# A change to a kernel

A Trainium2 kernel in raw Bass. Each change is traced through the code before it is run; then its result is given, and at the end why.

## The inputs

The reference program's inputs, by name, type and shape:

~~~text
x: float32 [32, 128, 128]
ctx_1024: float32 [32, 128, 128]
mask_BxS2_bf1: bool [32, 128]
mask_BxS_ik0: int32 [32, 128]
L0_xattn_Wq: float32 [128, 128]
L0_xattn_bq: float32 [128]
L0_xattn_Wk: float32 [128, 128]
L0_xattn_bk: float32 [128]
L0_xattn_Wv: float32 [128, 128]
L0_xattn_bv: float32 [128]
L0_xattn_Wo: float32 [128, 128]
L0_xattn_bo: float32 [128]
L0_ffn_w_gate: float32 [128, 8]
L0_ffn_w1: float32 [8, 128, 512]
L0_ffn_w2: float32 [8, 512, 128]
L1_xattn_Wq: float32 [128, 1024]
L1_xattn_Wkv: float32 [128, 2048]
L1_xattn_Wout: float32 [1024, 128]
L1_xattn_bout: float32 [128]
L1_ffn_w1: float32 [128, 512]
L1_ffn_b1: float32 [512]
L1_ffn_w2: float32 [512, 128]
L1_ffn_b2: float32 [128]
~~~

## The kernel

This version passes the check below. Parts that the changes do not touch are left out, as marked.

~~~python
import concourse.bass as bass
from concourse import mybir
from contextlib import ExitStack
FP32 = mybir.dt.float32
FP32R = mybir.dt.float32r
BF16 = mybir.dt.bfloat16
U8 = mybir.dt.uint8
U32 = mybir.dt.uint32
I32 = mybir.dt.int32
ALU = mybir.AluOpType
ACT = mybir.ActivationFunctionType
AXX = mybir.AxisListType.X
NB = 32
P = 128
NH = 16
G = 4
NU = NH // G
DH0 = P // NH
# ... lines 19 to 22 left out
HC = 4
REPS = 4
TILE = 2 * P
REGION = NB * P + TILE
MAX_TILES = 2 * NB * P // TILE + NE
EPS = 1e-5
FILL0 = 1e8
FILL1 = 1e6
def bf16_parts(value):
    import numpy as np
    parts, rest = [], np.float32(value)
    for _ in range(3):
        bits = np.array([rest], np.float32).view(np.uint32)
        part = ((bits + 0x7FFF + ((bits >> 16) & 1)) & 0xFFFF0000).astype(np.uint32).view(np.float32)[0]
        parts.append(float(part))
        rest = np.float32(rest - part)
    return parts
def over_steps(engine, step, first, last, ahead, behind=2):
    loop_start = (behind + 1) // 2
    loop_end = (NB - 1 - ahead) // 2
    for n in range(first, 2 * loop_start):
        step(n, n % 2)
    with engine.Fori(loop_start, loop_end) as i:
        step(i * 2, 0)
        step(i * 2 + 1, 1)
    for n in range(2 * loop_end, last + 1):
        step(n, n % 2)
def exists(m):
    return not isinstance(m, int) or 0 <= m < NB
# ... lines 52 to 55 left out
def wait(engine, semaphore, value):
    if isinstance(value, int) and value <= 0:
        return
    engine.wait_ge(semaphore, value)
def build(nc, x, ctx_in, mask_keys, mask_queries, wq0, bq0, wk0, bk0, wv0, bv0, wo0, bo0,
          gate_w, moe_w1, moe_w2, wq1, wkv1, wout1, bout1, ffn_w1, ffn_b1, ffn_w2, ffn_b2, out, c_dram, xs, ys):
    ctx = ExitStack()
    with ctx:
        def sb(name, shape, dt=FP32):
            return ctx.enter_context(nc.sbuf_tensor(name, shape, dt))
        def sem(name):
            return ctx.enter_context(nc.semaphore(name))
        ctx.enter_context(nc.allow_non_contiguous_dma(reason="small bias and weight layouts"))
        bank = [ctx.enter_context(nc.psum_tensor(f"bank{i}", [P, 512], FP32)) for i in range(8)]
        S_BANK, T_BANK = bank[0:2], bank[2:4]
# ... lines 71 to 73 left out
        one1 = sb("one1", [1, 1])
# ... lines 75 to 78 left out
        region = sb("region", [P, NE])
        upper = sb("upper", [P, P], BF16)
        onesb = sb("onesb", [P, P], BF16)
# ... lines 82 to 93 stand in the diff
        mk_bc = sb("mk_bc", [P, NB * P], U8)
        mk3 = sb("mk3", [3, NB * P], U8)
        mk_rows = sb("mk_rows", [P, NB * P], BF16)
# ... lines 97 to 104 left out
        A = sb("A", [P, NH, P])
# ... lines 106 to 117 left out
        XN = sb("XN", [P, 2, P])
        CX = sb("CX", [P, 2, P])
        XCT = sb("XCT", [P, 2, 2, P])
# ... lines 121 to 127 stand in the diff
        V1 = wide[:, 0:2 * PAIRS, :].rearrange("p (a k) s -> p a (k s)", a=2).rearrange("p a (h d) -> p a h d", h=NH)
        OT = wide[:, 2 * PAIRS:, :].rearrange("p (a k) s -> p a k s", a=2)
        OT0 = sb("OT0", [P, 2, P])
# ... lines 131 to 134 left out
        PR = sb("PR", [P, NU, G * P])
        PT = sb("PT", [P, 2, G * P])
        XND = sb("XND", [P, P])
        XDT = sb("XDT", [P, P])
        H = sb("H", [P, 2, HC, P])
# ... lines 140 to 161 left out
        XL, XT, YB = (PR[:, k, 0:TILE].rearrange("p (h s) -> p h s", h=2) for k in range(3))
        gidx = sb("gidx", [P, 2, 2], U32)
        GY = QF[:, 0, :, :].rearrange("p (a i) s -> p a i s", a=2)
        acc = QF[:, 1, 0:2, :]
        ld_setup, ld_w0, ld_w1, ld_ffn, ld_x = (sem(s) for s in ("ld_setup", "ld_w0", "ld_w1", "ld_ffn", "ld_x"))
        const_ready, pool_self, dve_self = (sem(s) for s in ("const_ready", "pool_self", "dve_self"))
        set_pe, set_copy, rows_moved, bd_zeroed = (sem(s) for s in ("set_pe", "set_copy", "rows_moved", "bd_zeroed"))
# ... lines 169 to 171 left out
        def wait_apart(engine, *counts):
            counts = [(s, v if isinstance(v, int) else engine.to_reg(v)) for s, v in counts]
            engine.wait_ge(const_ready, 1)
            for s, v in counts:
                wait(engine, s, v)
# ... lines 177 to 183 stand in the diff
        b = names("b", "xl tr xt h0 h1 hr0 hr1 y0 y1 yc0 yc1 st")
        mix = names("mix", "idx g0 g1 first done")
        d = names("d", "stat var veps rstd xn tr xct h hr y x")
# ... lines 187 to 189 left out
        def norm_dve_stats(dve, s, prev_x, m, p):
            if prev_x is not None:
                wait(dve, prev_x, m + 1)
            nc.vector.bn_stats(stats[:, p, :], X[:, m, :]).then_inc(s["stat"], 1)
            wait_apart(dve, (s["stat"], m + 1), (s["rstd"], m - 1))
            nc.vector.bn_aggr(mv[:, p, :], stats[:, p, :]).then_inc(s["var"], 1)
        def norm_pool(pool, s, m, p):
            p = 2 if s is d or s is rt else p
            wait_apart(pool, (s["var"], m + 1))
            nc.gpsimd.tensor_scalar(veps[:, p, :], mv[:, p, 1:2], EPS, None, ALU.add).then_inc(s["veps"], 1)
            wait(pool, s["veps"], m + 1)
            wait(pool, s["xn"], m if s is d or s is rt else m - 1)
            nc.gpsimd.tensor_tensor(rstd[:, p, :], veps[:, p, :], expo[:], ALU.pow).then_inc(s["rstd"], 1)
        def norm_dve_apply(dve, s, m, p):
            wait(dve, s["rstd"], m + 1)
            wait(dve, s["tr"], m - 1)
            nc.vector.tensor_scalar(XN[:, p, :], X[:, m, :], mv[:, p, 0:1], rstd[:, p, :],
                                    ALU.subtract, ALU.mult).then_inc(s["xn"], 1)
        def norm_alone_stats(dve, s, prev, m):
            wait_apart(dve, (prev, m + 1))
            nc.vector.bn_stats(stats[:, 2, :], X[:, bass.ds(m, 1), :].rearrange("p o d -> p (o d)")).then_inc(s["stat"], 1)
            wait_apart(dve, (s["stat"], m + 1), (s["rstd"], m))
            nc.vector.bn_aggr(mv[:, 2, :], stats[:, 2, :]).then_inc(s["var"], 1)
        def norm_alone_apply(dve, s, m):
# ... lines 214 to 217 left out
            nc.vector.tensor_scalar(XND[:], X[:, bass.ds(m, 1), :].rearrange("p o d -> p (o d)"), mv[:, 2, 0:1],
                                    rstd[:, 2, :], ALU.subtract, ALU.mult).then_inc(s["xn"], 1)
        def load_ctx(sp, s, m, p):
            wait(sp, s["tr"], m - 1)
            sp.dma_start(CX[:, p, :], ctx_in[m]).then_inc(s[f"ctx{p}"], 16)
        def scale_pool(pool, s, m, p, g):
            wait(pool, s["rd"], NU * m + g + 1)
            unit = PR[:, g, :].rearrange("p (j k) -> p j k", j=G)
            nc.gpsimd.tensor_tensor(unit, unit, rden[:, p, G * g:G * g + G].unsqueeze(2).broadcast_to([P, G, P]),
                                    ALU.mult).then_inc(s["nm"], 1)
        def diagonal(p):
            first = VZ[:, p, :, 0:DH0]
            (row, (step, count), inner) = first.ap
# ... lines 231 to 236 stand in the diff
                    for k in range(NU)]
        @block.sync
        def _(sp):
            for src, i in ((wq0, 0), (wk0, 1), (wv0, 2), (wo0, 3)):
                sp.dma_start(nat0[:, i, :], src).then_inc(ld_w0, 16)
            sp.dma_start(mq_i[:], mask_queries).then_inc(ld_setup, 16)
            sp.dma_start(mk_bc[:], flat_mask.partition_broadcast(P)).then_inc(ld_setup, 16)
# ... lines 244 to 254 stand in the diff
            sp.wait_ge(parts_ready, 1)
# ... lines 256 to 273 stand in the diff
            sp.wait_ge(rows_zeroed, 2)
            sp.dma_start(c_rows[0:3, :].rearrange("r (b s) -> r b s", b=NB), c_dram.rearrange("b r s -> r b s")).then_inc(c_loaded, 16)
            sp.wait_ge(rt["tiles"], 1)
            starts = [sp.value_load(tile_start[0:1, e:e + 1], min_val=0, max_val=MAX_TILES) for e in range(NE + 1)]
            for e in range(NE):
                fill = sp.value_load(fill_row[0:1, e:e + 1], min_val=e * REGION, max_val=e * REGION + NB * P)
                sp.dma_start(xs[bass.ds(fill, TILE), :].rearrange("(k p) d -> p k d", p=P),
                             zero[:].unsqueeze(1).broadcast_to([P, 2, P])).then_inc(rt["zeroed"], 16)
# ... lines 282 to 284 left out
            for e in range(NE):
                shift = sp.value_load(row_shift[0:1, e:e + 1], min_val=0, max_val=e * REGION)
                with sp.Fori(starts[e], starts[e + 1]) as t:
                    row = nc.s_assert_within(t * TILE + shift, e * REGION, e * REGION + NB * P)
                    wait_apart(sp, (b["tr"], t))
                    sp.dma_start(XL, xs[bass.ds(row, TILE), :].rearrange("(p h) d -> p h d", h=2)).then_inc(b["xl"], 16)
# ... lines 291 to 294 left out
            def step1(n, p):
                if exists(n + 2):
                    load_ctx(sp, c, n + 2, p)
# ... lines 298 to 300 left out
            over_steps(sp, step1, -2, NB + 1, 3)
# ... lines 302 to 304 left out
        def _(pool):
# ... lines 306 to 310 left out
            nc.gpsimd.iota(iota_e[:], [[1, NE]], base=0, channel_multiplier=0, allow_small_or_imprecise_dtypes=True)
            nc.gpsimd.iota(iota_t[:], [[TILE, NB - 1]], base=TILE, channel_multiplier=0, allow_small_or_imprecise_dtypes=True)
            nc.gpsimd.memset(onesb[:], 1.0)
            nc.gpsimd.memset(upper[:], 1.0).then_inc(pool_self, 1)
            nc.gpsimd.memset(zero[:], 0.0)
# ... lines 316 to 328 stand in the diff
            nc.gpsimd.affine_select(out=upper[:], in_=upper[:], compare_op=ALU.is_gt, fill=0.0, base=0,
                                    pattern=[[1, P]], channel_multiplier=-1).then_inc(pool_self, 1)
            nc.gpsimd.affine_select(out=ident[:], in_=ident[:], compare_op=ALU.not_equal, fill=1.0, base=0,
                                    pattern=[[-1, P]], channel_multiplier=1).then_inc(pool_self, 1)
            pool.wait_ge(pool_self, 6)
            nc.gpsimd.memset(one1[:], 1.0).then_inc(const_ready, 1)
            nc.gpsimd.memset(KBD[:].rearrange("p a g j s -> p (a g j s)").bitcast(FP32), 0.0).then_inc(bd_zeroed, 1)
            nc.gpsimd.memset(mk_rows[:], 0.0).then_inc(rows_zeroed, 1)
            nc.gpsimd.memset(c_rows[:], 0.0).then_inc(rows_zeroed, 1)
            def step0(n, p):
                if exists(n - 1):
                    wait_apart(pool, (a["rd"], n), (a["rt"], n - 1))
                    nc.gpsimd.tensor_copy(RB[:].rearrange("p (h d) -> p h d", h=NH),
# ... lines 342 to 349 stand in the diff
                        nc.gpsimd.indirect_dma_start(xs, bass.IndirectOffsetOnAxis(scat_idx[:, p, k - 1:k], 0), XK[:, p, :],
                                                     None).then_inc(rt[f"sc{p}"], 16)
# ... lines 352 to 358 stand in the diff
            with pool.Fori(0, total) as t:
                wait_apart(pool, (b["yc0"], t + 1), (b["yc1"], t + 1))
                pool.dma_start(ys[bass.ds(t * TILE, TILE), :].rearrange("(p h) d -> p h d", h=2), YB).then_inc(b["st"], 16)
            pool.wait_ge(rt["final"], 1)
            wait_apart(pool, (b["st"], total * 16))
            def step1(n, p):
                for k, (m, r, g) in enumerate(scaled_units(n, p)):
                    if exists(m):
                        scale_pool(pool, c, m, r, g)
                    if k == 0 and exists(n - 2):
                        norm_pool(pool, d, n - 2, p)
                    if k == 1 and exists(n + 2):
                        norm_pool(pool, c, n + 2, p)
                    if k == 2 and exists(n + 3):
                        g = n + 3
                        wait_apart(pool, (mix["done"], g - 1))
                        nc.gpsimd.tensor_copy(gidx[:, 1 - p, :].unsqueeze(2), slot[:, :, bass.ds(g, 1)]).then_inc(mix["idx"], 1)
                        wait_apart(pool, (mix["idx"], g + 1))
                        for i in range(2):
                            nc.gpsimd.indirect_dma_start(GY[:, 1 - p, i, :], None, ys,
                                                         bass.IndirectOffsetOnAxis(gidx[:, 1 - p, i:i + 1], 0)).then_inc(mix[f"g{1 - p}"], 16)
            over_steps(pool, step1, -3, NB + 1, 3)
        @block.scalar
        def _(act):
            for t, src in ((nat1[:, 0, :], wq1), (nat1[:, 1, :], wkv1[:, 0:INNER]), (wv1[:], wkv1[:, INNER:]),
                           (gw[:], gate_w), (wout[:], wout1.rearrange("(c p) d -> p c d", p=P))):
                act.dma_start(t, src).then_inc(ld_w1, 16)
            for t, src in ((w1[:], moe_w1.rearrange("e d h -> d e h")),
                           (w2[:], moe_w2.rearrange("e (c p) d -> p e c d", p=P)), (f1[:], ffn_w1),
                           (f2[:], ffn_w2.rearrange("(c p) d -> p c d", p=P)), (fb1[:], ffn_b1.rearrange("(c p) -> p c", p=P))):
                act.dma_start(t, src).then_inc(ld_ffn, 16)
            def read_xct(s, m, p, both, free_sem, free_count):
                M_BANK = M2_BANK if s is a else bank[7]
                act.wait_ge(s["tr"], m + 1)
                wait(act, free_sem, free_count)
                k = 2 if both else 1
                nc.scalar.activation(XCT[:, p, 0:k, :], M_BANK[:, 0:k * P].rearrange("p (k s) -> p k s", k=k),
                                     ACT.Copy).then_inc(s["xct"], 1)
            def exponentials(s, m, p, g):
                wait_apart(act, (s["mx"], NU * m + g + 1), (s["t"], NU * (m - 1) + g + 1))
                for j in range(G):
                    h = G * g + j
                    last = nc.scalar.activation(PR[:, g, j * P:(j + 1) * P], S_BANK[g % 2][:, j * P:(j + 1) * P], ACT.Exp,
                                                bias=nmx[:, p, h:h + 1], accum_out=den[:, p, h:h + 1])
                last.then_inc(s["e"], 1)
            def read_PT(s, m, g):
                act.wait_ge(s["t"], NU * m + g + 1)
# ... lines 406 to 429 stand in the diff
                    nc.scalar.activation(OT0[:, q, :], bank[6][:, 0:P], ACT.Copy).then_inc(a["oT"], 1)
                if exists(n):
# ... lines 432 to 435 left out
                if exists(m):
                    act.wait_ge(a["v0"], m + 1)
# ... lines 438 to 444 stand in the diff
            total = act.value_load(tile_start[0:1, NE:NE + 1], min_val=NE, max_val=MAX_TILES)
            with act.Fori(0, total) as t:
# ... lines 447 to 450 left out
            def step1(n, p):
                q, m = 1 - p, n + 1
                def read_v(half):
                    act.wait_ge(c["v"], 2 * m + half + 1)
                    wait(act, c["pv"], NU * (m - 1))
                    nc.scalar.activation(V1[:, q, 8 * half:8 * half + 8, :], bank[4][:].rearrange("p (h d) -> p h d", h=8),
                                         ACT.Copy).then_inc(c["vc"], 1)
                def read_heads(half):
                    act.wait_ge(c["pv"], NU * (n - 1) + 2 * half + 2)
                    wait(act, c["o"], n - 2)
                    nc.scalar.activation(OT[:, q, 4 * half:4 * half + 4, :].rearrange("p c s -> p (c s)"), bank[5 + half][:],
                                         ACT.Copy).then_inc(c["oT"], 1)
# ... lines 463 to 484 left out
            over_steps(act, step1, -2, NB + 1, 3)
        @block.vector
        def _(dve):
            chain = [0]
            def link(ins):
                chain[0] += 1
# ... lines 491 to 502 stand in the diff
            for t in range(2 * PAIRS // 4):
                dve.wait_ge(set_pe, 3 + t)
                i, k = t // 2, 4 * (t % 2)
                nc.vector.tensor_copy(qkT[:, i, k:k + 4, :].rearrange("p c s -> p (c s)"), bank[2 + t % 2][:]).then_inc(set_copy, 1)
            for g in range(NU):
                dve.wait_ge(set_pe, 7 + g)
                even_odd = A[:, 8 * (g // 2):8 * (g // 2) + 8, :].rearrange("p (j o) s -> p o j s", o=2)
                nc.vector.tensor_scalar(even_odd[:, g % 2], bank[2 + g % 2][:].rearrange("p (j s) -> p j s", j=G),
                                        float(DH1) ** -0.5, None, ALU.mult).then_inc(set_copy, 1)
# ... lines 512 to 518 stand in the diff
            nc.vector.tensor_tensor(brow_b[:, :, 2, :], brow_f[:, 0:4, 1, :], brow_b[:, :, 1, :],
                                    ALU.subtract).then_inc(parts_ready, 1)
            link(nc.vector.tensor_scalar(mq_f[:, 0, :], mq_i[:], -1.0, 1.0, ALU.mult, ALU.add))
            link(nc.vector.tensor_scalar(mq_f[:, 1, :], mq_f[:, 0, :], -FILL1, None, ALU.mult))
            link(nc.vector.tensor_copy(mq_b[:, 0, :], mq_f[:, 1, :]))
            link(nc.vector.tensor_tensor(mq_f[:, 2, :], mq_f[:, 1, :], mq_b[:, 0, :], ALU.subtract))
# ... lines 525 to 534 stand in the diff
                nc.vector.tensor_reduce(nmx[:, p, G * g:G * g + G], S_BANK[g % 2][:].rearrange("p (j k) -> p j k", j=G),
                                        AXX, ALU.max, negate=True).then_inc(s["mx"], 1)
            def sums_reciprocal(s, m, p, g):
                dve.wait_ge(s["e"], NU * m + g + 1)
                nc.vector.reciprocal(rden[:, p, G * g:G * g + G], den[:, p, G * g:G * g + G]).then_inc(s["rd"], 1)
            def read_PT(s, m, g):
                dve.wait_ge(s["t"], NU * m + g + 1)
# ... lines 542 to 548 stand in the diff
                    dve.wait_ge(a["e"], NU * n)
                    nc.vector.reciprocal(rden[:, q, :], den[:, q, :]).then_inc(a["rd"], 1)
                if exists(n - 1):
                    read_PT(a, n - 1, 2)
                if exists(n - 4):
                    dve.wait_ge(rt["cnt"], n - 3)
                    nc.vector.tensor_tensor(place[:], M_BANK[:, 0:NE], next_row[:], ALU.add).then_inc(rt["place"], 1)
                    wait(dve, rt["place"], n - 3)
                    nc.vector.tensor_tensor(next_row[:], M_BANK[:, NE:2 * NE], next_row[:], ALU.add).then_inc(rt["next"], 1)
                    nc.vector.tensor_tensor(picked[:], hot1[:], place[:].unsqueeze(1).broadcast_to([P, 2, NE]),
# ... lines 559 to 583 stand in the diff
                    dve.wait_ge(rt["lg"], n - 2)
                    nc.vector.tensor_copy(lgs[:], M_BANK[:, 0:NE]).then_inc(rt["lgc"], 1)
                if exists(n - 4):
                    wait(dve, rt["picked"], n - 3)
                    nc.vector.tensor_reduce(slot_f[:, :, bass.ds(n - 4, 1)].rearrange("p k o -> p (k o)"), picked[:], AXX,
                                            ALU.add).then_inc(rt["slots"], 1)
# ... lines 590 to 592 left out
                if exists(n - 4):
                    wait_apart(dve, (rt["slots"], n - 3), (rt[f"sc{p}"], 2 * loads(n - 6, p) if exists(n - 6) else 0))
                    nc.vector.tensor_copy(scat_idx[:, p, :].unsqueeze(2), slot_f[:, :, bass.ds(n - 4, 1)]).then_inc(rt["placed"], 1)
                if exists(n - 3):
                    wait_apart(dve, (rt["top8"], n - 2))
                    nc.vector.max_index(topi[:], top8[:], lgs[:]).then_inc(rt["topi"], 1)
                    nc.vector.tensor_copy(topv[:, :, bass.ds(n - 3, 1)], top8[:, 0:2].unsqueeze(2))
                if exists(n - 2):
                    norm_alone_apply(dve, rt, n - 2)
                if exists(n - 3):
                    wait_apart(dve, (rt["topi"], n - 2))
                    nc.vector.tensor_copy(tope[:, :, bass.ds(n - 3, 1)], topi[:, 0:2].unsqueeze(2)).then_inc(rt["tope"], 1)
                if exists(n - 3):
                    wait(dve, rt["tope"], n - 2)
                    nc.vector.tensor_tensor(hot1[:], iota_e[:].unsqueeze(1).broadcast_to([P, 2, NE]),
                                            tope[:, :, bass.ds(n - 3, 1)].broadcast_to([P, 2, NE]), ALU.is_equal).then_inc(rt["hot"], 1)
                if exists(n):
                    read_PT(a, n, 0)
                if exists(n - 3):
                    wait(dve, rt["hot"], n - 2)
                    wait(dve, rt["cnt"], n - 3)
                    nc.vector.tensor_tensor(chosen[:], hot1[:, 0, :], hot1[:, 1, :], ALU.add).then_inc(rt["chosen"], 1)
                if exists(n - 2):
# ... lines 616 to 639 stand in the diff
            e_axis = iota_e[:].unsqueeze(1).broadcast_to([P, NB, NE])
            nc.vector.tensor_copy(fill_row[:], next_row[:])
            nc.vector.tensor_tensor(gap[:], topv[:, 1, :], topv[:, 0, :], ALU.subtract).then_inc(rt["gap"], 1)
            link(nc.vector.tensor_tensor(place[:], next_row[:], region[:], ALU.subtract))
            span = route[3].rearrange("p n e -> p e n")[:, :, 0:NB - 1]
            link(nc.vector.tensor_tensor(span, place[:].unsqueeze(2).broadcast_to([P, NE, NB - 1]),
                                         iota_t[:].unsqueeze(1).broadcast_to([P, NE, NB - 1]), ALU.is_gt))
            link(nc.vector.tensor_reduce(tiles[:, 0, 0:NE], span, AXX, ALU.add))
            link(nc.vector.memset(tiles[:, 1:3, :], 0.0))
            link(nc.vector.tensor_scalar(tiles[:, 1, 1:NE + 1], tiles[:, 0, 0:NE], 1.0, None, ALU.add))
            now, other, shift = 1, 2, 1
            while shift < NE + 1:
                nc.vector.tensor_copy(tiles[:, other, 0:shift], tiles[:, now, 0:shift])
                link(nc.vector.tensor_tensor(tiles[:, other, shift:], tiles[:, now, shift:], tiles[:, now, 0:NE + 1 - shift], ALU.add))
                now, other, shift = other, now, 2 * shift
            nc.vector.tensor_copy(tile_start[:], tiles[:, now, :])
            link(nc.vector.tensor_scalar(tiles[:, 3, :], tiles[:, now, :], float(TILE), None, ALU.mult))
            link(nc.vector.tensor_tensor(place[:], region[:], tiles[:, 3, 0:NE], ALU.subtract))
# ... lines 658 to 680 left out
            def step1(n, p):
# ... lines 682 to 719 left out
                if exists(n - 2):
                    dve.wait_ge(d["tr"], n - 1)
                    wait(dve, d["h"], n - 2)
                    nc.vector.tensor_copy(XDT[:], bank[7][:, 0:P]).then_inc(d["xct"], 1)
# ... lines 724 to 727 left out
                if exists(n - 2):
                    dve.wait_ge(d["h"], n - 1)
                    wait(dve, d["y"], n - 2)
                    for k in range(HC):
                        last = nc.vector.tensor_scalar(H[:, 0, k, :], bank[4][:, k * P:(k + 1) * P], fb1[:, k:k + 1], 0.0,
                                                       ALU.add, ALU.max)
                    last.then_inc(d["hr"], 1)
# ... lines 735 to 743 left out
                if exists(n + 2):
                    norm_dve_apply(dve, c, n + 2, p)
                if exists(n - 2):
                    dve.wait_ge(d["y"], n - 1)
                    wait(dve, out_stored[p], loads(n - 4, p))
                    nc.vector.tensor_tensor(acc[:, p, :], bank[7][:, 0:P],
                                            X[:, bass.ds(n - 2, 1), :].rearrange("p o d -> p (o d)"),
                                            ALU.add).then_inc(d["x"], 1)
                if exists(n - 1):
                    dve.wait_ge(c["o"], n)
                    xrow = X[:, bass.ds(n - 1, 1), :].rearrange("p o d -> p (o d)")
                    nc.vector.tensor_tensor(xrow, bank[7][:, 0:P], xrow, ALU.add).then_inc(c["x"], 1)
            over_steps(dve, step1, -2, NB + 1, 3)
        @block.tensor
# ... lines 758 to 766 stand in the diff
            last.then_inc(set_pe, 1)
            pe.wait_ge(ld_w1, 80)
            for t in range(2 * PAIRS // 4):
# ... lines 770 to 772 left out
                for j in range(4):
                    last = nc.tensor.transpose(bank[2 + t % 2][:, j * P:(j + 1) * P], nat1[:, i, (k + j) * P:(k + j + 1) * P], ident[:])
                last.then_inc(set_pe, 1)
            for g in range(NU):
                pe.wait_ge(set_copy, 1 + 4 + max(0, g - 1))
                for j in range(G):
                    h = 8 * (g // 2) + 2 * j + g % 2
                    rows = slice(DH1 * (h % 2), DH1 * (h % 2 + 1))
                    last = mm(bank[2 + g % 2][:, j * P:(j + 1) * P], qkT[rows, 0, h // 2, :], qkT[rows, 1, h // 2, :],
                              start=True, stop=True)
                last.then_inc(set_pe, 1)
            pe.wait_ge(set_copy, 1 + 4 + NU)
            pe.wait_ge(rows_moved, 48)
            def transpose_in(s, m, p, both, m_free, m_count):
                M_BANK = M2_BANK if s is a else bank[7]
                pe.wait_ge(s["xn"], m + 1)
                if both:
                    pe.wait_ge(s[f"ctx{p}"], loads(m, p))
                wait(pe, m_free, m_count)
                last = nc.tensor.transpose(M_BANK[:, 0:P], XN[:, p, :], ident[:])
                if both:
                    last = nc.tensor.transpose(M_BANK[:, P:2 * P], CX[:, p, :], ident[:])
                last.then_inc(s["tr"], 1)
            def transpose_unit(s, m, g):
                wait(pe, s["e"] if s is a else s["nm"], NU * m + g + 1)
                wait(pe, s[f"pt{g % 2}"], 2 * m + g // 2)
                for j in range(G):
# ... lines 800 to 810 stand in the diff
                       skip_group_check=True)
                    mm(S_BANK[g % 2][:], QS[:, p, g, :], KBD[:, p, g, :, :].rearrange("p j s -> p (j s)"),
                       start=False, stop=True, skip_group_check=True).then_inc(a["s"], 1)
                def values(m, p, g):
                    wait(pe, a[f"pt{g % 2}"], 2 * m + g // 2 + 1)
                    if g == 0:
                        pe.wait_ge(a["vc"], m + 1)
                        wait(pe, a["oT"], m)
                    for j in range(G):
                        h = G * g + j
# ... lines 821 to 832 stand in the diff
                    if k == 1 and exists(n - 3):
                        wait(pe, rt["xct"], n - 2)
                        wait(pe, *((rt["next"], n - 3) if exists(n - 4) else (a["vc"], min(m, NB))))
                        mm(M_BANK[:, 0:NE], XDT[:], gw[:], start=True, stop=True).then_inc(rt["lg"], 1)
                    if exists(turned[0]):
                        transpose_unit(a, turned[0], turned[2])
                    if k == 0 and exists(n - 4):
                        wait(pe, a["vc"], min(m, NB) if isinstance(n, int) else m)
                        if isinstance(n, int) and n >= NB:
                            pe.wait_ge(rt["xct"], min(n - 2, NB))
                        wait(pe, rt["lgc"], n - 3)
# ... lines 844 to 851 stand in the diff
                        wait(pe, rt["xn"], n - 1)
                        wait(pe, *((rt["lgc"], n - 2) if exists(n - 3) else (a["vc"], m)))
                        nc.tensor.transpose(M_BANK[:, 0:P], XND[:], ident[:]).then_inc(rt["tr"], 1)
                    if k == 2 and exists(n - 1):
                        wait(pe, a["rb"], n)
                        wait(pe, a["oN"], n - 1)
                        nc.tensor.transpose(M2_BANK[:, 2 * P:3 * P], RB[:], ident[:]).then_inc(a["rt"], 1)
                    if k == 3 and exists(m):
# ... lines 860 to 878 stand in the diff
                for k in range(2):
                    last = nc.tensor.transpose(bank[2][:, k * P:(k + 1) * P], XL[:, k, :], ident[:])
                last.then_inc(b["tr"], 1)
# ... lines 882 to 884 left out
            for e in range(NE):
                with pe.Fori(starts[e], starts[e + 1]) as t:
                    pe.wait_ge(b["xt"], t + 1)
                    for k in range(2):
                        pe.wait_ge(b[f"hr{k}"], t)
                        for i in range(HC):
                            last = mm(bank[k][:, i * P:(i + 1) * P], w1[:, e, i * P:(i + 1) * P], XT[:, k, :], start=True, stop=True)
                        last.then_inc(b[f"h{k}"], 1)
                    transpose_tile(t + 1)
                    for k in range(2):
                        pe.wait_ge(b[f"hr{k}"], t + 1)
                        pe.wait_ge(b[f"yc{k}"], t)
                        for i in range(HC):
                            last = mm(bank[4 + k][:, 0:P], H[:, k, i, :], w2[:, e, i, :], start=(i == 0), stop=(i == HC - 1))
                        last.then_inc(b[f"y{k}"], 1)
            total = starts[NE]
            pe.wait_ge(c_loaded, 16)
            def step1(n, p):
                q, m = 1 - p, n + 1
                def project_v(half):
                    if half:
                        pe.wait_ge(c["vc"], 2 * m + 1)
                    else:
                        pe.wait_ge(c["yc"], NU * (m + 1))
                    mm(bank[4][:], XCT[:, q, 1, :], wv1[:, 512 * half:512 * half + 512], start=True, stop=True).then_inc(c["v"], 1)
                def project_y(g):
                    if g == 0:
                        pe.wait_ge(c["xct"], m + 1)
# ... lines 913 to 917 left out
                    for j in range(G):
                        last = mm(bank[4][:, j * P:(j + 1) * P], A[:, G * g + j, :], XCT[:, q, 0, :], start=True, stop=True)
# ... lines 920 to 928 left out
                def values(m, p, g):
# ... lines 930 to 934 left out
                    for j in range(G):
                        h = G * g + j
                        rows = slice(DH1 * (j % 2), DH1 * (j % 2 + 1))
                        cols = 2 * P * (g % 2) + P * (j // 2)
                        last = mm(bank[5 + g // 2][rows, cols:cols + P], V1[:, p, h, :], PT[:, g % 2, j * P:(j + 1) * P],
                                  start=True, stop=True)
                    last.then_inc(c["pv"], 1)
                for k, (scored, turned, used) in enumerate(slots(n, p)):
# ... lines 943 to 953 left out
                    if k == 2 and exists(n - 2):
# ... lines 955 to 960 left out
                        for kk in range(HC):
                            last = mm(bank[4][:, kk * P:(kk + 1) * P], f1[:, kk * P:(kk + 1) * P], XDT[:], start=True, stop=True)
# ... lines 963 to 1013 left out
    for name, rows in (("expert_inputs", NE * REGION), ("expert_outputs", MAX_TILES * TILE)):
        args.append(nc.dram_tensor(name, (rows, P), FP32, kind="Internal").ap())
# ... lines 1016 to 1018 left out
~~~

## The check

Each version is built for the chip and then run in the instruction-level simulator with its race detector on. The run must end, and the outputs must be finite and agree with the reference within bounds. A version can fail by a data race, a semaphore race, a deadlock, NaN or inf, wrong values, a read of memory that it has not written, or a refusal by the build. The simulator fills memory that was never written with NaN and refuses most reads of bytes that still belong to an earlier tile.

## Change 1, to the kernel above

~~~diff
--- before.py
+++ after.py
@@ -82,12 +82,12 @@
         zero = sb("zero", [P, P])
         X = sb("X", [P, NB, P])
         nat0 = sb("nat0", [P, 4, P])
-        wqk_rep = sb("wqk_rep", [P, 2, NU, P])
+        wqkT = sb("wqkT", [P, 2, P])
         wv0T = sb("wv0T", [P, P])
         wo0T = sb("wo0T", [P, P])
-        bqk = sb("bqk", [P, 2, NU])
-        patt = sb("patt", [1, 5, P])
-        pcol = sb("pcol", [P, 5])
+        bqk = sb("bqk", [P, 2])
+        patt = sb("patt", [1, P])
+        pcol = sb("pcol", [P, 1])
         brow_f = sb("brow_f", [1, 5, 3, P])
         brow_b = sb("brow_b", [1, 4, 3, P], BF16)
         brow = sb("brow", [P, 4, P], BF16)
@@ -121,7 +121,7 @@
         QF = sb("QF", [P, 2, NU, P])
         HF = sb("HF", [P, 2, NU, P])
         QS = sb("QS", [P, 2, NU, P], FP32R)
-        KS = sb("KS", [P, NU, P], FP32R)
+        QC, KC, PARTS = QF[:, 0, 0, :], QF[:, 1, 0, :], HF[:, 0, :, :]
         KBD = sb("KBD", [P, 2, NU, G, P], FP32R)
         wide = sb("wide", [P, 2 * 2 * PAIRS, P])
         XK = wide[:, 0:2, :]
@@ -177,7 +177,7 @@
         def names(prefix, words):
             return {w: sem(f"{prefix}_{w}") for w in words.split()}
         common = "stat var veps rstd xn ctx0 ctx1 tr xct "
-        a = names("a", common + "q k v0 qf kf hq hk vc qs bd ks s mx e rd rb t pt0 pt1 pv oT rt oN o x")
+        a = names("a", common + "kq v0 qc qh ql kc kh kl kw qw vc qs bd s mx e rd rb t pt0 pt1 pv oT rt oN o x")
         c = names("c", common + "v vc y yc s mx e rd nm t pt0 pt1 pv oT o x")
         rt = names("rt", "stat var veps rstd xn kept tr xct lg lgc top8 topi tope hot chosen cnt place next picked slots "
                          "placed sc0 sc1 zeroed tiles final gap egap")
@@ -231,6 +231,9 @@
             return bass.AP(first.tensor, first.offset, [row, [step + DH0, count], inner])
         def scaled_units(n, p):
             return [(n - 1, 1 - p, NU - 1)] + [(n, p, g) for g in range(NU - 1)]
+        def spread(m_parity, operand):
+            base = 2 * 4 * P * m_parity + 4 * P * operand
+            return ys[base:base + 4 * P, :]
         def slots(n, p):
             q = 1 - p
             return [((n, p, k), (n - 1, q, k + 2) if k < 2 else (n, p, k - 2), (n - 1, q, k + 1) if k < 3 else (n, p, 0))
@@ -244,11 +247,8 @@
             sp.dma_start(mk3[:], flat_mask.partition_broadcast(3)).then_inc(ld_setup, 16)
             for i, src in enumerate((bv0, bo0, bout1, ffn_b2)):
                 sp.dma_start(brow_f[0:1, i, 0, :], src.unsqueeze(0)).then_inc(ld_setup, 16)
-            for j in range(G):
-                for r in range(REPS):
-                    rows = slice((j * REPS + r) * DH0, (j * REPS + r + 1) * DH0)
-                    for i, src in enumerate((bq0, bk0)):
-                        sp.dma_start(bqk[rows, i, :], src.rearrange("(g j d) -> j d g", g=NU, j=G)[j]).then_inc(ld_setup, 16)
+            for i, src in enumerate((bq0, bk0)):
+                sp.dma_start(bqk[:, i:i + 1], src.unsqueeze(1)).then_inc(ld_setup, 16)
             for k in range(4):
                 sp.dma_start(X[:, 8 * k:8 * k + 8, :], x_v[:, 8 * k:8 * k + 8, :]).then_inc(ld_x, 16)
             sp.wait_ge(const_ready, 1)
@@ -256,18 +256,30 @@
             for r in range(3):
                 sp.dma_start(brow[r:r + 1, :, :], brow_b[0:1, :, r, :]).then_inc(rows_moved, 16)
             def step0(n, p):
-                if exists(n + 2):
-                    load_ctx(sp, a, n + 2, p)
                 if exists(n + 1):
                     m = n + 1
-                    wait_apart(sp, (a["ks"], m + 1), (a["s"], NU * (m - 1)))
+                    wait_apart(sp, (a["kw"], 16 * (m + 1)), (a["s"], NU * (m - 1)))
                     for j in range(G):
-                        rows = slice(j * REPS * DH0, (j + 1) * REPS * DH0)
-                        sp.dma_start(KBD[rows, 1 - p, :, j, :].bitcast(FP32), KS[rows, :, :].bitcast(FP32)).then_inc(a["bd"], 16)
+                        rows = spread(1 - p, 1).rearrange("(g j x) s -> j x g s", g=NU, j=G)[j]
+                        sp.dma_start(KBD[32 * j:32 * j + 32, 1 - p, :, j, :].bitcast(FP32), rows).then_inc(a["bd"], 16)
+                    wait_apart(sp, (a["qw"], 32 * (m + 1)))
+                    sp.dma_start(QS[:, 1 - p, :, :].bitcast(FP32),
+                                 spread(1 - p, 0).rearrange("(g x) s -> x g s", g=NU)).then_inc(a["qs"], 16)
+                if exists(n + 3):
+                    load_ctx(sp, a, n + 3, 1 - p)
+                if exists(n + 2):
+                    m = n + 2
+                    wait_apart(sp, (a["kl"], m + 1), (a["bd"], 16 * G * (m - 1)))
+                    sp.dma_start(spread(p, 1).rearrange("(c o i) s -> c o i s", o=2, i=2),
+                                 PARTS[:, 0:2, :].unsqueeze(1).broadcast_to([P, 2, 2, P])).then_inc(a["kw"], 16)
+                    wait_apart(sp, (a["ql"], m + 1), (a["qs"], 16 * (m - 1)))
+                    for o in range(2):
+                        sp.dma_start(spread(p, 0).rearrange("(c o i) s -> o c i s", o=2, i=2)[o],
+                                     PARTS[:, 2 + o, :].unsqueeze(1).broadcast_to([P, 2, P])).then_inc(a["qw"], 16)
             sp.wait_ge(bd_zeroed, 1)
             sp.dma_start(ys[2 * NB * P:, :].rearrange("(k p) d -> p k d", p=P),
                          zero[:].unsqueeze(1).broadcast_to([P, 2 * NE, P])).then_inc(rt["zeroed"], 16)
-            over_steps(sp, step0, -2, NB, 2)
+            over_steps(sp, step0, -3, NB, 3)
             sp.wait_ge(c_ready, 1)
             sp.dma_start(c_dram, mq_b[:]).then_inc(c_stored, 16)
             sp.wait_ge(c_stored, 16)
@@ -316,13 +328,8 @@
             nc.gpsimd.iota(next_row[:], [[REGION, NE]], base=0, channel_multiplier=0, allow_small_or_imprecise_dtypes=True)
             nc.gpsimd.iota(region[:], [[REGION, NE]], base=0, channel_multiplier=0, allow_small_or_imprecise_dtypes=True)
             for k in range(3):
-                nc.gpsimd.memset(patt[0:1, 4, k:k + 1], bf16_parts(FILL0)[k])
-            nc.gpsimd.memset(patt[0:1, 4, 3:], 0.0)
-            for k, low in ((0, (2, 3)), (1, (1, 3))):
-                row = patt[0:1, 2 * k:2 * k + 2, :].rearrange("o k (j r d) -> o k j r d", j=G, r=REPS)
-                for r in range(REPS):
-                    nc.gpsimd.memset(row[:, 0, :, r, :], -1.0 if r in low else 1.0)
-                    nc.gpsimd.memset(row[:, 1, :, r, :], 1.0 if r in low else 0.0)
+                nc.gpsimd.memset(patt[0:1, k:k + 1], bf16_parts(FILL0)[k])
+            nc.gpsimd.memset(patt[0:1, 3:], 0.0)
             pool.wait_ge(pool_self, 3)
             nc.gpsimd.memset(ones_row[0:3, :], 1.0)
             nc.gpsimd.memset(ones3[0:3, :], 1.0).then_inc(pool_self, 1)
@@ -342,8 +349,8 @@
                                           rden[:, 1 - p, :].unsqueeze(2).broadcast_to([P, NH, DH0])).then_inc(a["rb"], 1)
                 if exists(n - 2):
                     norm_pool(pool, rt, n - 2, p)
-                if exists(n + 2):
-                    norm_pool(pool, a, n + 2, p)
+                if exists(n + 3):
+                    norm_pool(pool, a, n + 3, 1 - p)
                 for k in (1, 2):
                     if exists(n - 4):
                         wait_apart(pool, (rt["placed"], n - 3), (rt["kept"], n - 3))
@@ -352,7 +359,7 @@
                 if exists(n - 2):
                     wait_apart(pool, (rt["xn"], n - 1), *([(rt[f"sc{p}"], 2 * loads(n - 4, p))] if exists(n - 4) else []))
                     nc.gpsimd.tensor_copy(XK[:, p, :], XND[:]).then_inc(rt["kept"], 1)
-            over_steps(pool, step0, -2, NB + 3, 2, 4)
+            over_steps(pool, step0, -3, NB + 3, 3, 4)
             pool.wait_ge(rt["tiles"], 1)
             total = pool.value_load(tile_start[0:1, NE:NE + 1], min_val=NE, max_val=MAX_TILES)
             pool.wait_ge(rt["zeroed"], (NE + 1) * 16)
@@ -406,24 +413,19 @@
                 wait(act, s["pv"], NU * m + g - 1)
                 nc.scalar.activation(PT[:, g % 2, :], T_BANK[g % 2][:], ACT.Copy).then_inc(s["pt1"], 1)
             def step0(n, p):
-                q, m = 1 - p, n + 1
-                if exists(m):
-                    read_xct(a, m, q, True, a["v0"], m - 1)
+                q, m, l = 1 - p, n + 1, n + 2
+                if exists(l):
+                    read_xct(a, l, p, True, a["v0"], l - 1)
                 if exists(n):
                     exponentials(a, n, p, 0)
+                if exists(l):
+                    act.wait_ge(a["qc"], l + 1)
+                    wait(act, a["qw"], 32 * l)
+                    nc.scalar.activation(PARTS[:, 2, :].bitcast(FP32R), QC, ACT.Copy).then_inc(a["qh"], 1)
+                if exists(n):
                     exponentials(a, n, p, 1)
                 if exists(n - 1):
                     read_PT(a, n - 1, 3)
-                if exists(m):
-                    act.wait_ge(a["q"], m + 1)
-                    wait(act, a["qs"], m)
-                    for g in range(NU):
-                        last = nc.scalar.activation(QF[:, 0, g, :], bank[4][:, g * P:(g + 1) * P], ACT.Identity,
-                                                    bias=bqk[:, 0, g:g + 1], scale=float(DH0) ** -0.5)
-                    last.then_inc(a["qf"], 1)
-                    act.wait_ge(a["qf"], m + 1)
-                    nc.scalar.activation(HF[:, 0, :, :].bitcast(FP32R), QF[:, 0, :, :], ACT.Copy,
-                                         scale=pcol[:, 0:1]).then_inc(a["hq"], 1)
                 if exists(n - 1):
                     act.wait_ge(a["pv"], NU * n)
                     wait(act, a["o"], n - 2)
@@ -438,7 +440,7 @@
                     wait(act, a["pv"], NU * (m - 1))
                     nc.scalar.activation(diagonal(q), M_BANK[:, 0:P].rearrange("p (h d) -> p h d", h=NH),
                                          ACT.Copy).then_inc(a["vc"], 1)
-            over_steps(act, step0, -2, NB, 2)
+            over_steps(act, step0, -3, NB, 3)
             act.wait_ge(rt["gap"], 1)
             nc.scalar.activation(egap[:], gap[:], ACT.Exp).then_inc(rt["egap"], 1)
             act.wait_ge(rt["tiles"], 1)
@@ -491,12 +493,7 @@
                 ins.then_inc(dve_self, 1)
                 dve.wait_ge(dve_self, chain[0])
             dve.wait_ge(set_pe, 2)
-            for i in range(2):
-                src = bank[1][:, i * P:(i + 1) * P].rearrange("p (g j d) -> p g j d", g=NU, j=G)
-                dst = wqk_rep[:, i, :, :].rearrange("p g (j r d) -> p g j r d", j=G, r=REPS)
-                for r in range(REPS):
-                    for g in range(NU):
-                        nc.vector.tensor_copy(dst[:, g, :, r, :], src[:, g, :, :])
+            nc.vector.tensor_copy(wqkT[:].rearrange("p i c -> p (i c)"), bank[1][:, 0:2 * P])
             nc.vector.tensor_copy(wv0T[:], bank[1][:, 2 * P:3 * P])
             nc.vector.tensor_copy(wo0T[:], bank[1][:, 3 * P:4 * P])
             nc.vector.memset(den[:, 0, :], 0.0).then_inc(set_copy, 1)
@@ -512,7 +509,7 @@
             SETUP_COPIES = 1 + 4 + NU
             dve.wait_ge(set_copy, SETUP_COPIES)
             link(nc.vector.memset(VZ[:], 0.0))
-            dve.wait_ge(ld_setup, 16 * (5 + 2 * G * REPS + 2))
+            dve.wait_ge(ld_setup, 16 * (5 + 2 + 2))
             link(nc.vector.tensor_copy(brow_b[:, :, 0, :], brow_f[:, 0:4, 0, :]))
             link(nc.vector.tensor_tensor(brow_f[:, 0:4, 1, :], brow_f[:, 0:4, 0, :], brow_b[:, :, 0, :], ALU.subtract))
             link(nc.vector.tensor_copy(brow_b[:, :, 1, :], brow_f[:, 0:4, 1, :]))
@@ -525,10 +522,10 @@
             link(nc.vector.tensor_copy(mq_b[:, 1, :], mq_f[:, 2, :]))
             nc.vector.tensor_tensor(mq_b[:, 2, :], mq_f[:, 2, :], mq_b[:, 1, :], ALU.subtract).then_inc(c_ready, 1)
             dve.wait_ge(set_pe, 1)
-            link(nc.vector.tensor_copy(pcol[:], bank[0][:, 0:5]))
+            link(nc.vector.tensor_copy(pcol[:], bank[0][:, 0:1]))
             dve.wait_ge(rows_zeroed, 1)
-            nc.vector.tensor_scalar(mk_rows[0:3, :], mk3[:], -1.0, pcol[0:3, 4:5], ALU.add, ALU.mult)
-            link(nc.vector.tensor_scalar(bqk[:, 0, :], bqk[:, 0, :], float(DH0) ** -0.5, None, ALU.mult))
+            nc.vector.tensor_scalar(mk_rows[0:3, :], mk3[:], -1.0, pcol[0:3, 0:1], ALU.add, ALU.mult)
+            link(nc.vector.tensor_scalar(bqk[:, 0:1], bqk[:, 0:1], float(DH0) ** -0.5, None, ALU.mult))
             dve.wait_ge(ld_x, 64)
             def row_max(s, m, p, g):
                 dve.wait_ge(s["s"], NU * m + g + 1)
@@ -542,7 +539,7 @@
                 wait(dve, s["pv"], NU * m + g - 1)
                 nc.vector.tensor_copy(PT[:, g % 2, :], T_BANK[g % 2][:]).then_inc(s["pt0"], 1)
             def step0(n, p):
-                q, m = 1 - p, n + 1
+                q, l = 1 - p, n + 2
                 if exists(n):
                     row_max(a, n, p, 0)
                 if exists(n - 1):
@@ -559,25 +556,26 @@
                                             ALU.mult).then_inc(rt["picked"], 1)
                 if exists(n - 2):
                     norm_alone_stats(dve, rt, a["x"], n - 2)
-                if exists(n + 2):
-                    norm_dve_stats(dve, a, None, n + 2, p)
-                if exists(m):
-                    dve.wait_ge(a["k"], m + 1)
-                    for g in range(NU):
-                        last = nc.vector.scalar_tensor_tensor(QF[:, 1, g, :], bank[4][:, g * P:(g + 1) * P],
-                                                              bqk[:, 1, g:g + 1], mk_bc[:, bass.ds(m * P, P)],
-                                                              ALU.add, ALU.mult)
-                    last.then_inc(a["kf"], 1)
+                if exists(n + 3):
+                    norm_dve_stats(dve, a, None, n + 3, q)
+                if exists(l):
+                    dve.wait_ge(a["kq"], l + 1)
+                    nc.vector.scalar_tensor_tensor(KC, bank[4][:, 0:P], bqk[:, 1:2], mk_bc[:, bass.ds(l * P, P)],
+                                                   ALU.add, ALU.mult).then_inc(a["kc"], 1)
+                    wait(dve, a["qh"], l)
+                    nc.vector.tensor_scalar(QC, bank[4][:, P:2 * P], float(DH0) ** -0.5, bqk[:, 0:1],
+                                            ALU.mult, ALU.add).then_inc(a["qc"], 1)
                 if exists(n):
                     row_max(a, n, p, 1)
-                if exists(m):
-                    dve.wait_ge(a["kf"], m + 1)
-                    nc.vector.tensor_scalar(HF[:, 1, :, :].bitcast(FP32R), QF[:, 1, :, :], pcol[:, 2:3], None,
-                                            ALU.mult).then_inc(a["hk"], 1)
-                    dve.wait_ge(a["hk"], m + 1)
-                    wait(dve, a["bd"], 16 * G * m)
-                    nc.vector.scalar_tensor_tensor(KS[:], QF[:, 1, :, :], pcol[:, 3:4], HF[:, 1, :, :],
-                                                   ALU.mult, ALU.add).then_inc(a["ks"], 1)
+                if exists(l):
+                    dve.wait_ge(a["kc"], l + 1)
+                    wait(dve, a["kw"], 16 * l)
+                    nc.vector.tensor_copy(PARTS[:, 0, :].bitcast(FP32R), KC).then_inc(a["kh"], 1)
+                    dve.wait_ge(a["kh"], l + 1)
+                    nc.vector.tensor_tensor(PARTS[:, 1, :].bitcast(FP32R), KC, PARTS[:, 0, :], ALU.subtract).then_inc(a["kl"], 1)
+                    dve.wait_ge(a["qh"], l + 1)
+                    wait(dve, a["qw"], 32 * l)
+                    nc.vector.tensor_tensor(PARTS[:, 3, :].bitcast(FP32R), QC, PARTS[:, 2, :], ALU.subtract).then_inc(a["ql"], 1)
                 if exists(n):
                     row_max(a, n, p, 2)
                 if exists(n - 3):
@@ -616,24 +614,19 @@
                     dve.wait_ge(rt["tr"], n - 1)
                     wait(dve, rt["lg"], n - 2)
                     nc.vector.tensor_copy(XDT[:], M_BANK[:, 0:P]).then_inc(rt["xct"], 1)
-                if exists(m):
-                    dve.wait_ge(a["hq"], m + 1)
-                    wait(dve, a["s"], NU * (m - 1))
-                    nc.vector.scalar_tensor_tensor(QS[:, q, :, :], QF[:, 0, :, :], pcol[:, 1:2], HF[:, 0, :, :],
-                                                   ALU.mult, ALU.add).then_inc(a["qs"], 1)
                 if exists(n):
                     row_max(a, n, p, 3)
                 if exists(n - 1):
                     dve.wait_ge(a["oT"], n)
                     wait(dve, a["rt"], n)
                     nc.vector.tensor_tensor(OT0[:, q, :], OT0[:, q, :], M2_BANK[:, 2 * P:3 * P], ALU.mult).then_inc(a["oN"], 1)
-                if exists(n + 2):
-                    norm_dve_apply(dve, a, n + 2, p)
+                if exists(n + 3):
+                    norm_dve_apply(dve, a, n + 3, q)
                 if exists(n - 1):
                     dve.wait_ge(a["o"], n)
                     xrow = X[:, bass.ds(n - 1, 1), :].rearrange("p o d -> p (o d)")
                     nc.vector.tensor_tensor(xrow, M2_BANK[:, 0:P], xrow, ALU.add).then_inc(a["x"], 1)
-            over_steps(dve, step0, -2, NB + 3, 2, 4)
+            over_steps(dve, step0, -3, NB + 3, 3, 4)
             dve.wait_ge(rt["slots"], NB)
             dve.wait_ge(rt["next"], NB)
             dve.wait_ge(a["x"], NB)
@@ -758,9 +751,7 @@
         def _(pe):
             mm = nc.tensor.matmul
             pe.wait_ge(const_ready, 1)
-            for k in range(5):
-                last = mm(bank[0][:, k:k + 1], patt[0:1, k, :], one1[:], start=True, stop=True)
-            last.then_inc(set_pe, 1)
+            mm(bank[0][:, 0:1], patt[:], one1[:], start=True, stop=True).then_inc(set_pe, 1)
             pe.wait_ge(ld_w0, 64)
             for i in range(4):
                 last = nc.tensor.transpose(bank[1][:, i * P:(i + 1) * P], nat0[:, i, :], ident[:])
@@ -800,11 +791,11 @@
                     last = nc.tensor.transpose(T_BANK[g % 2][:, j * P:(j + 1) * P], PR[:, g, j * P:(j + 1) * P], ident[:])
                 last.then_inc(s["t"], 1)
             def step0(n, p):
-                q, m = 1 - p, n + 1
+                q, m, l = 1 - p, n + 1, n + 2
                 def scores(m, p, g):
                     waits = [(a["e"], NU * m + g - 1)]
                     if g == 0:
-                        waits += [(a["qs"], m + 1), (a["bd"], 16 * G * (m + 1))]
+                        waits += [(a["qs"], 16 * (m + 1)), (a["bd"], 16 * G * (m + 1))]
                     wait_apart(pe, *waits)
                     mm(S_BANK[g % 2][:].rearrange("p (j k) -> p j k", j=G), ones3[:],
                        mk_rows[:, bass.ds(m * P, P)].unsqueeze(1).broadcast_to([P, G, P]), start=True, stop=False,
@@ -821,12 +812,12 @@
                         last = mm(bank[6][:, 0:P], VZ[:, p, h, :], PT[:, g % 2, j * P:(j + 1) * P],
                                   start=(h == 0), stop=(h == NH - 1))
                     last.then_inc(a["pv"], 1)
-                def project(i, name, free_sem, free_count):
-                    pe.wait_ge(a["xct"], m + 1)
-                    wait(pe, free_sem, free_count)
-                    for g in range(NU):
-                        last = mm(bank[4][:, g * P:(g + 1) * P], wqk_rep[:, i, g, :], XCT[:, q, i, :], start=True, stop=True)
-                    last.then_inc(a[name], 1)
+                def project():
+                    pe.wait_ge(a["xct"], l + 1)
+                    wait(pe, a["kc"], l)
+                    wait(pe, a["qc"], l)
+                    mm(bank[4][:, 0:P], wqkT[:, 1, :], XCT[:, p, 1, :], start=True, stop=True)
+                    mm(bank[4][:, P:2 * P], wqkT[:, 0, :], XCT[:, p, 0, :], start=True, stop=True).then_inc(a["kq"], 1)
                 for k, (scored, turned, used) in enumerate(slots(n, p)):
                     if exists(scored[0]):
                         scores(*scored)
@@ -844,8 +835,8 @@
                         wait(pe, rt["chosen"], n - 3)
                         mm(M_BANK[:, 0:NE], upper[:], chosen[:], start=True, stop=True)
                         mm(M_BANK[:, NE:2 * NE], onesb[:], chosen[:], start=True, stop=True).then_inc(rt["cnt"], 1)
-                    if k == 0 and exists(m):
-                        transpose_in(a, m, q, True, *((a["xct"], m) if isinstance(n, int) and n < 2 else (a["x"], n - 1)))
+                    if k == 0 and exists(l):
+                        transpose_in(a, l, p, True, *((a["xct"], l) if isinstance(n, int) and n < 2 else (a["x"], n - 1)))
                     if exists(used[0]):
                         values(*used)
                     if k == 2 and exists(n - 2):
@@ -860,19 +851,17 @@
                         wait(pe, *((rt["xct"], n - 1) if exists(n - 2) else (a["vc"], m)))
                         mm(M_BANK[:, 0:P], XCT[:, q, 1, :], wv0T[:], start=True, stop=False)
                         mm(M_BANK[:, 0:P], ones3[:], brow[:, 0, :], start=False, stop=True).then_inc(a["v0"], 1)
-                    if k == 0 and exists(m):
-                        project(1, "k", a["qf"], m)
-                    if k == 1 and exists(m):
-                        project(0, "q", a["kf"], m + 1)
+                    if k == 0 and exists(l):
+                        project()
                     if k == 3 and exists(n - 1):
                         wait(pe, a["oN"], n)
-                        if exists(m):
-                            pe.wait_ge(a["xct"], m + 1)
+                        if exists(l):
+                            pe.wait_ge(a["xct"], l + 1)
                         else:
                             wait(pe, a["x"], n - 1)
                         mm(M2_BANK[:, 0:P], OT0[:, q, :], wo0T[:], start=True, stop=False)
                         mm(M2_BANK[:, 0:P], ones3[:], brow[:, 1, :], start=False, stop=True).then_inc(a["o"], 1)
-            over_steps(pe, step0, -2, NB + 3, 2, 4)
+            over_steps(pe, step0, -3, NB + 3, 3, 4)
             pe.wait_ge(ld_ffn, 80)
             def transpose_tile(t):
                 pe.wait_ge(b["xl"], t * 16 + 16)
~~~

### Trace

1. Hunks, in order.
- Buffers: `wqk_rep` becomes `wqkT` [P,2,P]; `bqk` is [P,2], `patt` [1,P], `pcol` [P,1]. `KS` goes. `QC`, `KC`, `PARTS` alias `QF` and `HF`.
- Names: `a` loses q, k, qf, kf, hq, hk, ks and gains kq, qc, qh, ql, kc, kh, kl, kw, qw. `bd` and `qs` stay single semaphores.
- `spread` names 512-row blocks of `ys`.
- SP: two bias loads; `step0` loads KBD and QS from `ys`, stores parts into `ys`, and loads context for n+3.
- Pool: shorter `patt` memsets; the norm moves to n+3.
- ACT: `read_xct` moves to l = n+2; a new `qh` copy; the QF/HF work goes.
- DVE: one weight copy, a smaller setup wait, a new KC/QC/PARTS chain, norm at n+3.
- PE: one pattern matmul, `project()` into bank 4, transposes for l, `qs` counted as 16(m+1).
- Every `over_steps` of a `step0` now has first -3 and ahead 3.

2. Setup counts. `ld_setup` gets mask_queries, mk_bc, mk3, four brow rows and two biases, which is nine in the printed lines. The wait is 16*(5+2+2) = 144, also nine. The old total 5+32+2 differed only by the 32 bias loads now made 2, so the count agrees. `patt[:]` is [1,128] against `one1` [1,1], giving 128x1 in bank 0, and `pcol` copies column 0. The three fill parts reach partitions 0..2, which `pcol[0:3, 0:1]` reads.

3. Is the layout through `ys` right? K is stored as row 4c+2o+i = part i. Q is stored as row 4c+2o+i = part 2+o. Over o and i the products give (qh+ql)(kh+kl). Channel c = 32g+8j+d gives row 128g+32j+4d+2o+i, so `"(g j x) s -> j x g s"` with x = 32 puts head j at partitions 32j..32j+31, group g. QS takes x = 128 per g. Both match the KBD blocks. The blocks end at row 2048, below the zeroed area that starts at 2*NB*P = 8192.

4. Loop bounds. With NB = 32 and behind 2, the prologue is -3..1, the loop 2..27, the tail 28..32. With behind 4 the loop is 4..27. n+3 reaches 30 and n-4 reaches 0, so no index leaves the range. Parities: n+1 and n+3 use 1-p, n+2 uses p, as written.

5. SBUF and PSUM reuse. `XN[q]` for n+3 waits `tr` >= n+2, so the transpose of n+1 is done. `CX` waits the same count. `XCT[p]` for l waits `v0` >= n+1, the last read by n. Bank 4 waits `kc` and `qc` >= l. For M2_BANK, the transpose of l waits `x` >= n-1, and the output matmul later waits `xct` >= l+1. No gap appears here.

6. Is PARTS overwritten too early? `kh` waits `kw` >= 16*l and `ql` waits `qw` >= 32*l, so the stores of l-1 have landed. ACT writes part 2 after `qw` >= 32*l, which follows `ql` of l-1. `QC` waits `qh` >= l, and DVE's own `stat` wait in step n, on a `bn_stats` issued after its earlier read, stands before the rewrite. The rewriting of KC follows `kl` behind the same `stat` wait. The stores of l wait `kl` and `ql`.

7. `kw` and `qw` as counters. In step n SP waits `kw` >= 16(n+2), the store of n+1, before the store of n+2 is issued. `qw` >= 32(n+2) likewise precedes the next pair. Only full totals are waited on, so no later increment can help.

8. Can `bd` and `qs` hold increments of two blocks at once? In step n SP waits
`wait_apart(sp, (a["kw"], 16 * (m + 1)), (a["s"], NU * (m - 1)))`
with m = n+1, so `s` >= 4n. That says the scores of n-1 are done, which proves block n-1's loads. Block n's loads were issued in step n-1 and nothing here covers them. In the old code `ks` followed `wait(dve, a["bd"], 16 * G * m)`, so block m-1 had landed before block m was issued. That wait went with its block.

9. Is another chain a replacement? The store of m = n+1 in SP step n-1 waits `kl` >= n+2. DVE does `kl` for n+1 in step n-1, after `row_max(a, n-1, p, 1)`. This proves `bd` up to block n-1, that is 64n, not block n. `(a["bd"], 16 * G * (m - 1))` there asks for 64n too. `ql` and `qh` come from the same step n-1. The context wait concerns `tr` only.

10. First trips by hand. SP step -1 issues four bd DMAs and one qs DMA for block 0. It then stores block 1 and waits for `bd` >= 0, which is skipped. SP step 0 waits `kw` >= 32, which is the store of block 1, and `s` >= 0, skipped. It then issues bd for block 1. PE's first score waits `bd` >= 64 and `qs` >= 16. Up to 128 and 32 can be arriving. The 64 can be met by some engines of block 0 plus some of block 1.

11. Middle trip, n = 10. SP issues block 11 once `s` >= 40 and `kw` >= 192. PE's `scores(10, p, 0)` waits `bd` >= 704. Block 10 adds 640 to 704 and block 11 adds 704 to 768, with nothing between them. The PE wait is not ordered before block 11's increments. `qs` has the same gap: 160 to 176 and 176 to 192 against a wait for 176.

12. Does one SP queue settle this? The Trainium skill's DMA page says completion is not FIFO per issuing engine, and that two DMAs in flight on one semaphore can pass a wait before the first has landed. Context loads in this kernel use `ctx0` and `ctx1` by parity; `bd` and `qs` do not. The question stays open against the code.

13. Remaining: deadlock. PE step n needs bd of n (SP step n-1), which needs `kw` of n (SP step n-2), which needs `kl` of n (DVE step n-2). SP step n needs `s` >= 4n from PE step n-1. ACT's wait on `qc` comes after `exponentials(a, n, p, 0)`, and PE's `project()` sits in k = 0 before any need of `e` for (n,1). No cycle shows in the printed lines. Later MoE stores into `ys` follow `rt["tiles"]`, which follows all of `a["x"]`, hence all reads of the spread blocks.

14. Operands. Each new DVE op reads at most one PSUM tensor; `scalar_tensor_tensor` has bank 4 plus SBUF. QC's add takes one immediate and one pointer scalar. No refusal is visible.

15. Weighing. Arithmetic, layout, reuse and progress hold. The fault is the single `bd` and `qs` semaphores carrying two blocks in flight, which PE's wait in `scores` can pass by mixed increments; it appears at block 0 against block 1. Wrong data would follow only in slow timings, so the semaphore report should come first. The remaining doubt is how strictly the detector treats loads from one queue.

Verdict before the run: it fails with a semaphore race (chance of passing: 27 in 100).

### Result

The version passed the check. It also gave the right result on a Trainium2 chip.

## Why change 1 passed

A near version failed with a data race:

~~~text
PsumBankConflict: PSUM bank conflict (core 0): Activation READ(bank4) and the earlier DVE READ(bank4) both use PSUM bank 4, partitions 0-31, and nothing orders them: the earlier instruction is DVE instruction #32 and engine Activation is only synchronized with DVE instructions through #29.
[cut]
~~~

From that version to this one:

~~~diff
--- before.py
+++ after.py
@@ -420,8 +420,4 @@
                     exponentials(a, n, p, 0)
                 if exists(l):
-                    act.wait_ge(a["kq"], l + 1)
-                    wait(act, a["ql"], l)
-                    nc.scalar.activation(QC, bank[4][:, P:2 * P], ACT.Identity, bias=bqk[:, 0:1],
-                                         scale=float(DH0) ** -0.5).then_inc(a["qc"], 1)
                     act.wait_ge(a["qc"], l + 1)
                     wait(act, a["qw"], 32 * l)
@@ -567,4 +563,7 @@
                     nc.vector.scalar_tensor_tensor(KC, bank[4][:, 0:P], bqk[:, 1:2], mk_bc[:, bass.ds(l * P, P)],
                                                    ALU.add, ALU.mult).then_inc(a["kc"], 1)
+                    wait(dve, a["qh"], l)
+                    nc.vector.tensor_scalar(QC, bank[4][:, P:2 * P], float(DH0) ** -0.5, bqk[:, 0:1],
+                                            ALU.mult, ALU.add).then_inc(a["qc"], 1)
                 if exists(n):
                     row_max(a, n, p, 1)
~~~

Two places carry the risk.

Bank 4 now holds K in columns 0 to P and Q in P to 2P, released by one `kq`. The near version read Q on ACT while DVE read K. The message names that conflict, and DVE #32 is likely the `KC` read. Its ACT waits, `kq` and `ql`, did not order it after that read. Here both reads stand on DVE. ACT reads only `QC`, after `act.wait_ge(a["qc"], l + 1)`, and `project()` waits for `kc` and `qc` before rewriting the bank. The PSUM page forbids two engines in one bank and quadrant together, read against read included.

The second is the shared `bd` and `qs`. SP issues block n's loads, then the K store of block n+1. Step n waits `(a["kw"], 16 * (m + 1))`, that store's full count, before issuing block n+1's loads. The slowest dimension of the store is 128 on both sides (the partitions of `PARTS`, the `c` rows of `ys`), so by the DMA page's rule it uses all 16 engines. That page says a semaphore increment is strongly ordered: it lands only after every earlier write of its engine. The full `kw` therefore covers block n's data and increments. That the detector credits this order is likely; no message prints its model.

The trace in hindsight. Step 8 went wrong: "Block n's loads were issued in step n-1 and nothing here covers them." It quoted the `kw` wait and used only `s`. Step 7 had already found that this wait covers the store of n+1, and SP's printed order places that store after block n's `bd` and `qs` DMAs.

Step 12 took "not FIFO per issuing engine" as the whole rule. The DMA page's example is a later DMA with k = 1; a later one with k = 16 touches every engine, and its strongly ordered increments follow their earlier writes. Step 10 is therefore wrong to say that 128 and 32 increments can be arriving at once: `kw` >= 32 requires block 1's store, queued behind block 0's loads, so block 1's loads cannot mix into the 64 or the 16. Steps 11 and 15 repeat the error. The counts in step 9 are right, but it looked only at the waits before the store of n+1 and never at that store's own completion through `kw`.

Step 5 checked bank 4 only against PE's rewrite. It never asked which engines read the two halves, the place where the near version failed.

To carry over. When a change removes a wait between DMAs that share a semaphore, look for a later DMA of the same queue, on all 16 engines, whose full count is awaited before the next issue. When two results are packed into one PSUM bank, list every engine that reads either half.
